# A change to a kernel

A Trainium2 kernel in raw Bass. Each change is traced through the code before it is run; then its result is given, and at the end why.

## The inputs

From the reference program:

~~~python
kernel_name = 'mk_metaformer_d1_conv_nchw256_r4_e692e5'
~~~

The reference program's inputs, by name, type and shape:

~~~text
x: float32 [16, 64, 32, 32]
L0_conv_w1: float32 [64, 64, 2, 3]
L0_conv_gamma1: float32 [64]
L0_conv_beta1: float32 [64]
L0_conv_mean1: float32 [64]
L0_conv_var1: float32 [64]
L0_conv_w2: float32 [64, 64, 2, 3]
L0_conv_gamma2: float32 [64]
L0_conv_beta2: float32 [64]
L0_conv_mean2: float32 [64]
L0_conv_var2: float32 [64]
L0_ffn_gate_w: float32 [64, 16]
L0_ffn_gate_b: float32 [16]
L0_ffn_w1: float32 [16, 64, 128]
L0_ffn_w2: float32 [16, 64, 128]
L0_ffn_w3: float32 [16, 128, 64]
~~~

## The kernel

This version passes the check below. Parts that the changes do not touch are left out, as marked.

~~~python
from contextlib import ExitStack
import concourse.bass as bass
from concourse import mybir
ALU = mybir.AluOpType
ACT = mybir.ActivationFunctionType
AX = mybir.AxisListType
F32 = mybir.dt.float32
F32R = mybir.dt.float32r
BF16 = mybir.dt.bfloat16
F16 = mybir.dt.float16
U32 = mybir.dt.uint32
I32 = mybir.dt.int32
P = 128
# ... lines 14 to 17 left out
LEAST_WEIGHT = 2.0 ** -30
EXPONENT_BITS = 0x7F800000
LINES = 20
# ... lines 21 to 29 left out
AT_WEIGHT, AT_TOKEN, ROW = 64, 68, 72
NOWHERE = 1 << 20
def metaformer_kernel(nc, x, w1, gamma1, beta1, mean1, var1, w2, gamma2, beta2, mean2, var2,
                      gate_w, gate_b, ffn_w1, ffn_w2, ffn_w3, out):
    B, C, H, W = x.shape
    E, D, HID = ffn_w1.shape
    _, _, KH, KW = w1.shape
    HW = H * W
    PAIRS = B // 2
    CW = 512
    CH = HW // CW
    ROWS = CW // W
    TPC = CW // P
    TILES = 2 * CH * TPC
    TOKENS = B * HW
    PAGES = TOKENS // P + LINES - 1
    BY = 4
    GROUPS = -(-PAGES // BY)
    STRIDE = 2 * D
    PAYLOADS = 4
    LOADS = 8
# ... lines 51 to 56 stand in the diff
    out_pairs = out.rearrange("(q two) c h w -> q (two c) (h w)", two=2)
    pages = nc.dram_tensor("pages", [GROUPS * BY * P, ROW], F32, kind="Internal").ap()
    results = nc.dram_tensor("results", [TOKENS, D], F32, kind="Internal").ap()
    with ExitStack() as ctx:
        def sb(name, shape, dt):
            return ctx.enter_context(nc.sbuf_tensor(name, shape, dt))
        def bank(name, cols=CW):
            return ctx.enter_context(nc.psum_tensor(name, [P, cols], F32))
        def sem(name):
            return ctx.enter_context(nc.semaphore(name))
        ident = sb("ident", [P, P], F32)
# ... lines 68 to 98 left out
        page_row_int = sb("page_row_int", [P, 2], I32)
        page_row = sb("page_row", [P, 2], F32)
# ... lines 101 to 108 left out
        largest = sb("largest", [P, 3], F32)
        largest_of = sb("largest_of", [3, 1], F32)
        largest_on = sb("largest_on", [3, 3], F32)
        three_ones = sb("three_ones", [3, P], F32)
# ... lines 113 to 115 left out
        x_in = [sb(f"x_in{i}", [P, HW], F32) for i in range(2)]
# ... lines 117 to 124 left out
        x_ln = sb("x_ln", [P, HW], F32)
        bn_sum = sb("bn_sum", [P, HW], F32)
# ... lines 127 to 150 left out
        left_int = sb("left_int", [P, LINES], I32)
        left_b = sb("left_b", [P, LINES], BF16)
        full = sb("full", [P, LINES], F32)
        begun = [sb(f"begun{i}", [P, LINES], F32) for i in range(2)]
        added = sb("added", [P, LINES], F32)
        opened = sb("opened", [P, PAIRS, 1 + LINES], F32)
        reached = sb("reached", [P, 2, PAIRS * (1 + LINES)], F32)
# ... lines 158 to 163 stand in the diff
        roster = sb("roster", [P, 2, PER_LINE], I32)
        all_one = sb("all_one", [P, LINES], F32)
        offset = sb("offset", [P, LINES], F32)
        base = sb("base", [P, LINES], F32)
        back = sb("back", [P, LINES], F32)
        base_old = sb("base_old", [P, LINES], F32)
        page_in = [sb(f"page_in{i}", [P, BY, D + ROW], F32) for i in range(LOADS)]
        xs_hi = [sb(f"xs_hi{i}", [P, CW], F32R) for i in range(2)]
        xs_lo = [sb(f"xs_lo{i}", [P, CW], F32R) for i in range(2)]
        act_s = [xc[:, i * CW:(i + 1) * CW] for i in range(2)]
        scaled = [sq[:, CW:HW], branch1[:, CW:HW]]
        hidden = [sb(f"hidden{i}", [P, CW], F32) for i in range(2)] + [sq[:, 0:CW]]
        late = branch1[:, 0:CW].bitcast(F16)
        hidden_hi = [sb(f"hidden_hi{i}", [P, CW], F16) for i in range(2)] + [late[:, 0:CW]]
# ... lines 178 to 184 stand in the diff
        small = bank("small")
        lines = bank("lines")
        cen = [up[0][:, c * CW:(c + 1) * CW] for c in range(CH)]
# ... lines 188 to 193 stand in the diff
        table_link = sem("table_link")
        bn_in, gate_in, conv_in, down_in = sem("bn_in"), sem("gate_in"), sem("conv_in"), sem("down_in")
        up_in = [sem(f"up_in{m}") for m in range(2)]
        x_loaded = [sem(f"x_loaded{i}") for i in range(2)]
        blanked = sem("blanked")
        pool_made, dve_made, tables_made = sem("pool_made"), sem("dve_made"), sem("tables_made")
# ... lines 200 to 205 stand in the diff
        guessed = [sem(f"guessed{n}") for n in range(2)]
        refined = [sem(f"refined{n}") for n in range(2)]
        weights_placed = sem("weights_placed")
        widened, norm_ready, x_ln_ready = sem("widened"), sem("norm_ready"), sem("x_ln_ready")
        conv1_ready, relu1_ready, conv1_read = sem("conv1_ready"), sem("relu1_ready"), sem("conv1_read")
        conv2_ready, conv2_read, relu_ready, x2_ready = sem("conv2_ready"), sem("conv2_read"), sem("relu_ready"), sem("x2_ready")
        centered2, squared2, copied2 = sem("centered2"), sem("squared2"), sem("copied2")
        var2_ready, var2_read, rstd2_ready = sem("var2_ready"), sem("var2_read"), sem("rstd2_ready")
        turned_ready, channels_ready = sem("turned_ready"), sem("channels_ready")
        gate_ready, gate_read, route_link = sem("gate_ready"), sem("gate_read"), sem("route_link")
        gap_ready, gap_done = sem("gap_ready"), sem("gap_done")
        chosen_ready, chosen_turned, chosen_read = sem("chosen_ready"), sem("chosen_turned"), sem("chosen_read")
        counts_ready, hot_ready, ranks_ready, slots_ready = sem("counts_ready"), sem("hot_ready"), sem("ranks_ready"), sem("slots_ready")
        scattered = [sem(f"scattered{i}") for i in range(PAYLOADS)]
        page_loaded = [sem(f"page_loaded{i}") for i in range(LOADS)]
        rows_turned, xs_hi_ready, xs_ready = sem("rows_turned"), sem("xs_hi_ready"), sem("xs_ready")
        up_ready, silu_done, hidden_done = sem("up_ready"), sem("silu_done"), sem("hidden_done")
        scaled_done = sem("scaled_done")
        hidden_turned, hi_done, lo_done = sem("hidden_turned"), sem("hi_done"), sem("lo_done")
        down_done, low_read, result_ready = sem("down_done"), sem("low_read"), sem("result_ready")
        returned = [sem(f"returned{i}") for i in range(LOADS)]
        result_loaded = [sem(f"result_loaded{q}") for q in range(PAIRS)]
        last_loaded = [sem(f"last_loaded{c}") for c in range(CH)]
        back_ready, back_read = sem("back_ready"), sem("back_read")
        stored = [sem(f"stored{i}") for i in range(OUTS)]
        PM_IDENT, PM_MEAN, PM_GATE, PM_TABLES, PM_BN = 3, 8, 11, 18, 19
        DM_CENTER, DM_ZEROS, DM_TWICE, DM_EPS, DM_ALL = 5, 8, 10, 12, 15
        WM_LARGEST, WM_SCALES = 4, 10
        block = ctx.enter_context(nc.Block())
        def cols(c):
            return slice(c * CW, (c + 1) * CW)
# ... lines 237 to 245 stand in the diff
            def load(q):
                if q >= 2:
                    sp.wait_ge(x2_ready, CH * (q - 1))
                sp.dma_start(x_in[q % 2][:, :], x_pairs[q]).then_inc(x_loaded[q % 2], 16)
            load(0)
            sp.dma_start(conv_raw[0:C, :], w1.rearrange("o c i j -> o (c i j)")).then_inc(conv_in, 16)
            sp.dma_start(conv_raw[C:P, :], w2.rearrange("o c i j -> o (c i j)")).then_inc(conv_in, 16)
            for i, v in enumerate((gamma1, beta1, mean1, var1, gamma2, beta2, mean2, var2)):
                sp.dma_start(bn_rows[i:i + 1, :], v.rearrange("(one c) -> one c", one=1)).then_inc(bn_in, 16)
            sp.wait_ge(pool_made, PM_GATE)
            for half in range(2):
                sp.dma_start(gate_mat[half * D:(half + 1) * D, half, :], gate_w).then_inc(gate_in, 16)
            sp.dma_start(gate_bias[:, :], gate_b.partition_broadcast(P)).then_inc(gate_in, 16)
            load(1)
            for m, w in enumerate((ffn_w1, ffn_w2)):
                for half in range(2):
                    sp.dma_start(up_raw[half * D:(half + 1) * D, m, :, :],
                                 w.rearrange("e d h -> d e h")).then_inc(up_in[m], 16)
            sp.dma_start(down_raw[:, :, :], ffn_w3.rearrange("e h d -> h e d")).then_inc(down_in, 16)
            for q in range(2, PAIRS):
                load(q)
# ... lines 267 to 287 stand in the diff
                    if g == groups_of_pair(q) + 3 + LOADS:
                        result_store(q)
            def all_returned(groups):
                for i in range(LOADS):
                    sp.wait_ge(returned[i], 16 * sum(pages_of(g) for g in range(i, groups, LOADS)))
# ... lines 293 to 305 stand in the diff
        @block.gpsimd
        def _(pool):
            pool.memset(ident[:, :], 0.0).then_inc(pool_made, 1)
            pool.memset(mean_mat[:, :], 0.0).then_inc(pool_made, 1)
            pool.wait_ge(pool_made, 2)
            pool.affine_select(out=ident[:, :], in_=ident[:, :], compare_op=ALU.not_equal, fill=1.0,
                               base=0, pattern=[[-1, P]], channel_multiplier=1).then_inc(pool_made, 1)
            for half in range(2):
                pool.wait_ge(pool_made, PM_IDENT + half)
# ... lines 315 to 325 left out
            pool.iota(rank_int[:, :], [[-1, E]], base=E, channel_multiplier=0).then_inc(pool_made, 1)
            pool.wait_ge(pool_made, PM_GATE)
            pool.iota(place_int[:, :], [[0, 1]], base=0, channel_multiplier=1).then_inc(pool_made, 1)
            pool.iota(counted[:, :], [[1, 8]], base=0, channel_multiplier=0).then_inc(pool_made, 1)
            pool.iota(token_int[:, :], [[1, TILES]], base=0, channel_multiplier=TILES).then_inc(pool_made, 1)
            pool.memset(upper[:, :], 1.0).then_inc(pool_made, 1)
            pool.wait_ge(pool_made, 15)
            pool.affine_select(out=upper[:, :], in_=upper[:, :], compare_op=ALU.is_gt, fill=0.0,
                               base=0, pattern=[[1, P]], channel_multiplier=-1).then_inc(pool_made, 1)
            pool.iota(line_int[:, :], [[1, LINES]], base=1, channel_multiplier=0).then_inc(pool_made, 1)
            pool.iota(page_row_int[:, :], [[P * P, 2]], base=0, channel_multiplier=P).then_inc(pool_made, 1)
            pool.wait_ge(dve_made, DM_EPS)
            pool.tensor_tensor(bn_tmp[:, :, 0:1], bn_tmp[:, :, 0:1],
                               minus_half[:, 0:2].unsqueeze(2), ALU.pow).then_inc(pool_made, 1)
            for j in range(PER_LINE):
                for l in range(LINES):
                    pool.memset(expert_of[:, j, l:l + 1], float(expert_on(l, j) * STRIDE)).then_inc(experts_set, 1)
            pool.wait_ge(blanked, 64)
            def scatter(q):
                pool.wait_ge(channels_ready, CH * (q + 1))
                pool.wait_ge(slots_ready, q + 1)
                for t in range(TILES):
                    pool.indirect_dma_start(
                        out=pages, out_offset=bass.IndirectOffsetOnAxis(ap=slot_int[q % PAYLOADS][:, t:t + 1], axis=0),
                        in_=payload[q % PAYLOADS][:, t, :], in_offset=None)\
                        .then_inc(scattered[q % PAYLOADS], 16)
            for q in range(PAIRS):
                scatter(q)
            for n in range(PAGES):
# ... lines 355 to 360 stand in the diff
                    in_=result[g % LOADS][:, k, :], in_offset=None,
                    bounds_check=TOKENS - 1, oob_is_err=False).then_inc(returned[g % LOADS], 16)
        @block.scalar
        def _(act):
# ... lines 365 to 401 left out
            def wide(c, q):
# ... lines 403 to 405 left out
                half = TILES // 2
# ... lines 407 to 445 left out
            def make_hi(m):
                if m == 0:
                    act.wait_ge(blanked, 64)
                    act.wait_ge(up_in[0], 32)
                else:
                    act.wait_ge(weights_made, WM_SCALES)
                if m == 0:
                    act.activation(up_w[:, :, 0, :], up_raw[:, 0, :, :], ACT.Copy).then_inc(hi_made, 1)
                elif m == 1:
                    act.activation(up_w[:, :, 1, :], up_raw[:, 1, :, :], ACT.Copy, scale=scales[:, 0:1])\
                        .then_inc(hi_made, 1)
                else:
                    act.activation(down_w[:, :, 0:D], down_raw[:, :, :], ACT.Copy, scale=scales[:, 1:2])\
                        .then_inc(hi_made, 1)
            act.wait_ge(dve_made, DM_ZEROS)
            for t in range(PAIRS + 3):
# ... lines 462 to 485 left out
                        relu(c, s)
                if a < PAIRS:
                    root(0, a)
                    for c in range(CH):
# ... lines 490 to 497 stand in the diff
                    act.wait_ge(up_ready, BY * (g - 1))
                width = pages_of(g) * P
                act.activation(xs_hi[g % 2][:, 0:width], small[:, 0:width], ACT.Copy).then_inc(xs_hi_ready, 1)
            def silu(n):
# ... lines 502 to 505 left out
                act.activation(act_s[n % 2].rearrange("p (j h) -> p j h", j=PER_LINE), gates, ACT.Silu)\
                    .then_inc(silu_done, 1)
# ... lines 508 to 513 left out
            def hidden_high(n):
# ... lines 515 to 517 left out
                act.activation(hidden_hi[n % 3][:, :], turn[n % 2][:, :], ACT.Copy).then_inc(hi_done, 1)
            def low_copy(g):
                n = pages_of(g)
                act.wait_ge(down_done, BY * g + n)
                if g >= 2:
                    act.wait_ge(result_ready, g - 1)
                both = lines[:, :].rearrange("p (n a d) -> p n a d", n=BY, a=2)
                act.activation(low_sum[g % 2][:, 0:n, :], both[:, 0:n, 1, :], ACT.Copy).then_inc(low_read, 1)
# ... lines 526 to 535 left out
            for q in range(EARLY, PAIRS):
                for c in range(CH):
                    act.wait_ge(back_read, CH * q + c + 1)
                    act.dma_start(out_pairs[q][:, cols(c)], out_sb[q % OUTS][:, cols(c)]).then_inc(stored[q % OUTS], 16)
        @block.tensor
        def _(pe):
# ... lines 542 to 552 left out
            def center(c, q):
# ... lines 554 to 559 left out
                for half in range(2):
                    at = slice(c * CW + half * CW // 2, c * CW + (half + 1) * CW // 2)
# ... lines 562 to 564 left out
            def center2(c, q):
# ... lines 566 to 569 left out
                for half in range(2):
                    at = slice(c * CW + half * CW // 2, c * CW + (half + 1) * CW // 2)
# ... lines 572 to 653 left out
            for t in range(PAIRS + 3):
# ... lines 655 to 658 left out
                if 0 <= s < PAIRS:
                    if s == 0:
                        pe.wait_ge(weights_made, 1)
# ... lines 662 to 682 left out
                if a < PAIRS:
                    if a == 0:
                        pe.wait_ge(pool_made, PM_GATE)
                        pe.wait_ge(dve_made, DM_TWICE + 1)
                        pe.wait_ge(weights_made, 1)
                    variance(0, a)
                if r >= 0:
                    if r == 0:
                        pe.wait_ge(tables_made, 12)
                    count(r)
                if a < PAIRS:
                    for c in range(CH):
# ... lines 695 to 702 stand in the diff
                    last = pe.transpose(small[:, k * P:(k + 1) * P], page_in[g % LOADS][:, k, 0:2 * D], ident[:, :])
                last.then_inc(rows_turned, 1)
            def experts_of(n):
                _, values = nc.values_load_multi_w_load_instructions(
                    roster[n % P:n % P + 1, n // P, :],
                    engines=[mybir.EngineType.PE], min_val=0, max_val=(E - 1) * STRIDE,
                    skip_runtime_bounds_check_because="the offsets are sums of one of a line's experts and zeros")
# ... lines 710 to 724 left out
            def turn_hidden(n):
# ... lines 726 to 729 left out
                if n + 1 in back_step:
                    q, c = back_step[n + 1]
                    pe.wait_ge(back_read, CH * q + c + 1)
# ... lines 733 to 736 left out
            def down_product(n, experts):
# ... lines 738 to 743 left out
                at = k * 2 * D
                for j, e in enumerate(experts):
                    pe.matmul(lines[:, at:at + 2 * D], hidden_hi[n % 3][:, j * P:(j + 1) * P],
                              weights[:, bass.ds(e, 2 * D)], start=(j == 0), stop=False, skip_group_check=True)
                    last = pe.matmul(lines[:, at:at + D], hidden_lo[n % 3][:, j * P:(j + 1) * P],
                                     weights[:, bass.ds(e, D)], start=False, stop=(j == PER_LINE - 1),
                                     skip_group_check=True)
                last.then_inc(down_done, 1)
            def turn_back(c, q, target):
                pe.wait_ge(result_loaded[q] if q < PAIRS - 1 else last_loaded[c], 16)
# ... lines 754 to 767 stand in the diff
            experts = {0: experts_of(0)}
            for n in range(PAGES + LAG):
                if n < PAGES:
                    up_product(n, experts[n])
                if n % BY == 1 and n // BY + 1 < GROUPS:
                    turn_rows(n // BY + 1)
# ... lines 774 to 777 left out
                if n in back_step:
                    q, c = back_step[n]
                    pe.wait_ge(lo_done, n - 2)
                    turn_back(c, q, turn[(n - 1) % 2])
                if 0 <= n - LAG < PAGES:
# ... lines 783 to 788 stand in the diff
            dve.memset(warm[:, :], 0.0).then_inc(dve_made, 1)
            dve.memset(blank, 0.0).then_inc(tables_made, 1)
            dve.wait_ge(tables_made, 1)
            dve.memset(blank[:, :, AT_TOKEN:AT_TOKEN + 1].bitcast(I32), NOWHERE).then_inc(tables_made, 1)
            dve.wait_ge(pool_made, PM_MEAN - 1)
            dve.tensor_copy(ident_b[:, :], ident[:, :]).then_inc(dve_made, 1)
            dve.tensor_tensor(center_mat[:, :], ident[:, :], mean_mat[:, :], ALU.subtract).then_inc(dve_made, 1)
# ... lines 796 to 802 left out
            def batch_norms(part):
# ... lines 804 to 808 left out
                if part == 1:
                    dve.wait_ge(bn_turned, 1)
                    dve.tensor_copy(bn_raw[:, :], turn[1][:, 0:8]).then_inc(dve_made, 1)
                    dve.wait_ge(dve_made, DM_TWICE + 1)
                    dve.tensor_scalar(bn_tmp[:, :, 0:1], raw[:, :, 3:4], EPS_BN, None, ALU.add).then_inc(dve_made, 1)
                    return
                dve.wait_ge(pool_made, PM_BN)
                dve.tensor_tensor(bn[:, :, 0:1], bn_tmp[:, :, 0:1], raw[:, :, 0:1], ALU.mult).then_inc(dve_made, 1)
                dve.wait_ge(dve_made, DM_EPS + 1)
                dve.tensor_tensor(bn_tmp[:, :, 1:2], raw[:, :, 2:3], bn[:, :, 0:1], ALU.mult).then_inc(dve_made, 1)
                dve.wait_ge(dve_made, DM_EPS + 2)
                dve.tensor_tensor(bn[:, :, 1:2], raw[:, :, 1:2], bn_tmp[:, :, 1:2], ALU.subtract).then_inc(dve_made, 1)
                dve.wait_ge(dve_made, DM_ALL)
            def place_taps():
# ... lines 823 to 826 left out
                for half in range(2):
                    rows = slice(half * C, (half + 1) * C)
                    for k in range(2):
                        last = dve.tensor_copy(conv_w[rows, k, :, rows], turned_taps[rows, :, k, :])
                last.then_inc(weights_made, 1)
            def make_tables():
                dve.wait_ge(pool_made, PM_TABLES)
                dve.tensor_copy(upper_b[:, :], upper[:, :])
                dve.memset(ones_b[:, :], 1.0)
                dve.memset(line_hot[:, TILES:TILES + 1, :], 0.0)
                dve.memset(left_b[:, :], 0.0)
                dve.memset(begun[0][:, :], 0.0)
# ... lines 839 to 845 stand in the diff
                    dve.memset(payload[i][:, :, AT_TOKEN + 1:ROW], 0.0)
                    dve.tensor_scalar(payload[i][:, :, AT_TOKEN:AT_TOKEN + 1].bitcast(I32), token_int[:, :].unsqueeze(2),
                                      i * TILES * P, None, ALU.add)
                dve.tensor_copy(counted_f[:, :], counted[:, :]).then_inc(tables_made, 1)
# ... lines 850 to 859 left out
                dve.tensor_scalar(place[:, 2:3], place[:, 4:5], 3.0, None, ALU.is_equal).then_inc(tables_made, 1)
                dve.wait_ge(tables_made, 8)
                dve.tensor_reduce(place[:, 3:4], place[:, 0:3], AX.X, ALU.add).then_inc(tables_made, 1)
# ... lines 863 to 865 left out
            def more_tables():
# ... lines 867 to 880 left out
                dve.tensor_tensor(on_tile[:, :], place[:, 5:6].to_broadcast([P, 8]), counted_f[:, :],
                                  ALU.is_equal).then_inc(link, 1)
# ... lines 883 to 886 left out
            def find_largest(m):
                if m < 2:
                    dve.wait_ge(up_in[m], 32)
                    source = up_raw[:, m, :, :].rearrange("p e h -> p (e h)")
                else:
                    dve.wait_ge(down_in, 16)
# ... lines 893 to 909 stand in the diff
                then(dve.tensor_scalar(scales[:, 1:2], scales[:, 1:2], 2.0 ** 14, None, ALU.mult), 9)
                then(dve.tensor_scalar(scales[:, :].bitcast(U32), scales[:, :].bitcast(U32), EXPONENT_BITS, None,
                                       ALU.bitwise_and), 10)
                then(dve.scalar_tensor_tensor(out=unscale[:, 0:1], in0=scales[:, 0:1], scalar=2.0, in1=scales[:, 1:2],
                                              op0=ALU.mult, op1=ALU.mult), 11)
                dve.reciprocal(unscale[:, 1:2], unscale[:, 0:1]).then_inc(weights_made, 1)
            def make_low(m):
                dve.wait_ge(hi_made, m + 1)
                if m == 0:
                    dve.tensor_tensor(up_w[D:P, :, 0, :], up_raw[D:P, 0, :, :], up_w[D:P, :, 0, :].bitcast(F32),
                                      ALU.subtract).then_inc(lo_made, 1)
                elif m == 1:
                    dve.scalar_tensor_tensor(out=up_w[D:P, :, 1, :], in0=up_raw[D:P, 1, :, :], scalar=scales[D:P, 0:1],
                                             in1=up_w[D:P, :, 1, :].bitcast(F32), op0=ALU.mult, op1=ALU.subtract)\
                        .then_inc(lo_made, 1)
                else:
                    dve.scalar_tensor_tensor(out=down_w[:, :, D:2 * D], in0=down_raw[:, :, :], scalar=scales[:, 1:2],
                                             in1=down_w[:, :, 0:D], op0=ALU.mult, op1=ALU.subtract).then_inc(lo_made, 1)
            links = 0
            def then(ins):
                nonlocal links
                links += 1
                ins.then_inc(route_link, 1)
            def settled(back=0):
                dve.wait_ge(route_link, links - back)
            def spread(a, n):
                return a.unsqueeze(2).to_broadcast([P, TILES, n])
            def x_norm(c, q):
                dve.wait_ge(norm_ready, CH * q + c + 1)
                dve.wait_ge(copied, CH * q + c + 1)
                dve.tensor_tensor(x_ln[:, cols(c)], turn[c][:, :], xc[:, cols(c)], ALU.mult).then_inc(x_ln_ready, 1)
            def conv2(c, q):
                dve.wait_ge(conv2_ready, CH * q + c + 1)
                dve.wait_ge(x_ln_ready, CH * q + c + 1)
                dve.scalar_tensor_tensor(out=bn_sum[:, cols(c)], in0=cv[c], scalar=bn[:, 1, 0:1],
                                         in1=x_ln[:, cols(c)], op0=ALU.mult, op1=ALU.add).then_inc(conv2_read, 1)
# ... lines 946 to 949 left out
            def newton(n, q):
# ... lines 951 to 954 left out
                dve.scalar_tensor_tensor(out=slack[:, n, :], in0=guess[:, n, :], scalar=-0.5, in1=guess[:, n, :],
                                         op0=ALU.mult, op1=ALU.mult).then_inc(refined[n], 1)
                dve.wait_ge(refined[n], q + 1)
                dve.scalar_tensor_tensor(out=slack[:, n, :], in0=var_ps[n], scalar=eps, in1=slack[:, n, :],
                                         op0=ALU.add, op1=ALU.mult).then_inc((var_read, var2_read)[n], 1)
                dve.wait_ge((var_read, var2_read)[n], q + 1)
                dve.scalar_tensor_tensor(out=rstd[:, n, :], in0=slack[:, n, :], scalar=1.5, in1=guess[:, n, :],
                                         op0=ALU.add, op1=ALU.mult).then_inc((rstd_ready, rstd2_ready)[n], 1)
            def channels(c, q):
                dve.wait_ge(turned_ready, CH * q + c + 1)
                dve.wait_ge(rstd2_ready, q + 1)
                if c == 0 and q >= PAYLOADS:
                    dve.wait_ge(scattered[q % PAYLOADS], 16 * TILES * (q // PAYLOADS))
                half = slice(c * TILES // 2, (c + 1) * TILES // 2)
                dve.tensor_tensor(payload[q % PAYLOADS][:, half, 0:C],
                                  turn[c][:, :].rearrange("p (t d) -> p t d", d=C),
                                  rstd[:, 1, half].unsqueeze(2).to_broadcast([P, TILES // 2, C]), ALU.mult)\
                    .then_inc(channels_ready, 1)
            def ranks():
                return first_rank[:, :].unsqueeze(1).to_broadcast([P, TILES, E])
            def top_one(n, pick):
                then(dve.tensor_reduce(best[:, n, :], logits[:, :, :], AX.X, ALU.max))
                if n == 1:
                    settled()
                    dve.tensor_tensor(gap[:, :], best[:, 0, :], best[:, 1, :], ALU.subtract).then_inc(gap_ready, 1)
# ... lines 980 to 1017 left out
            def line_parts(q):
                rows = payload[q % PAYLOADS]
# ... lines 1020 to 1023 left out
                if q >= PAYLOADS:
                    dve.wait_ge(scattered[q % PAYLOADS], 16 * TILES * (q // PAYLOADS))
                    then(dve.tensor_scalar(rows[:, :, AT_TOKEN:AT_TOKEN + 1].bitcast(I32), token_int[:, :].unsqueeze(2),
                                           q * TILES * P, None, ALU.add))
            def weights(q):
# ... lines 1029 to 1032 left out
                dve.tensor_tensor(payload[q % PAYLOADS][:, :, AT_WEIGHT:AT_WEIGHT + PER_LINE], sided[:, :, :],
                                  by_x[:, :, :], ALU.mult).then_inc(weights_placed, 1)
# ... lines 1035 to 1071 left out
            def slots(q):
# ... lines 1073 to 1082 left out
                then(dve.tensor_tensor(rank_old[:, :, :], rank_old[:, :, :], line_hot[:, 0:TILES, :], ALU.mult))
                settled()
                then(dve.tensor_reduce(slot[:, :], rank_old[:, :, :], AX.X, ALU.add))
                then(dve.tensor_copy(left_b[:, :], left_int[:, :]))
                settled(1)
                if q >= PAYLOADS:
# ... lines 1089 to 1094 stand in the diff
                    dve.wait_ge(roster_made, count)
# ... lines 1096 to 1102 stand in the diff
                step(dve.tensor_reduce(pairs_behind[:, :], reached[:, :, :].rearrange("p h (q l) -> p h q l", l=ends)
                                       [:, :, :, LINES], AX.X, ALU.add), 3)
                step(dve.scalar_tensor_tensor(out=line_of[:, :], in0=pairs_behind[:, :], scalar=-float(ends),
                                              in1=total_reached[:, :], op0=ALU.mult, op1=ALU.add), 4)
                step(dve.tensor_tensor(on_page[:, :, :], line_of[:, :].unsqueeze(2).to_broadcast([P, 2, LINES]),
                                       line_number[:, :].unsqueeze(1).to_broadcast([P, 2, LINES]), ALU.is_equal), 5)
# ... lines 1109 to 1118 left out
            batch_norms(2)
            make_tables()
            more_tables()
            for t in range(PAIRS + 4):
                a, s, b, r, z = t, t - 1, t - 2, t - 3, t - 4
# ... lines 1124 to 1132 stand in the diff
                    second_choice(r)
                if 0 <= b < PAIRS:
                    for c in range(CH):
                        channels(c, b)
                    score(b)
# ... lines 1138 to 1144 left out
                if a < PAIRS:
                    newton(0, a)
                if 0 <= r < PAIRS:
                    find_line(r)
                    line_parts(r)
# ... lines 1150 to 1161 stand in the diff
                dve.tensor_tensor(xs_lo[g % 2][:, 0:width], small[:, 0:width], xs_hi[g % 2][:, 0:width].bitcast(F32),
                                  ALU.subtract).then_inc(xs_ready, 1)
            def hide(n):
                g, k = n // BY, n % BY
                if n >= 3:
                    dve.wait_ge(hidden_turned, n - 2)
                values = up[n % 2][:, :].rearrange("p (j m h) -> p j m h", j=PER_LINE, m=2)[:, :, 1, :]
                dve.wait_ge(silu_done, n + 1)
                for j in range(SCALED, PER_LINE):
                    at = slice(j * HID, (j + 1) * HID)
# ... lines 1172 to 1176 left out
                dve.tensor_tensor(hidden[n % 3][:, 0:SCALED * HID], scaled[n % 2][:, 0:SCALED * HID],
                                  act_s[n % 2][:, 0:SCALED * HID], ALU.mult).then_inc(hidden_done, 1)
# ... lines 1179 to 1182 left out
            def add_halves(g):
                n = pages_of(g)
                dve.wait_ge(low_read, g + 1)
                if g >= LOADS:
                    dve.wait_ge(returned[g % LOADS], 16 * BY * (g // LOADS))
                both = lines[:, :].rearrange("p (n a d) -> p n a d", n=BY, a=2)
                dve.tensor_tensor(result[g % LOADS][:, 0:n, :], both[:, 0:n, 0, :], low_sum[g % 2][:, 0:n, :],
                                  ALU.add).then_inc(result_ready, 1)
            def add_input(c, q, source):
                dve.wait_ge(back_ready, CH * q + c + 1)
                if c == 0 and q >= OUTS:
                    dve.wait_ge(stored[q % OUTS], 16 * (q // OUTS))
                dve.scalar_tensor_tensor(out=out_sb[q % OUTS][:, cols(c)], in0=source, scalar=unscale[:, 1:2],
                                         in1=x2[:, q, cols(c)], op0=ALU.mult, op1=ALU.add).then_inc(back_read, 1)
# ... lines 1197 to 1231 left out
~~~

## The check

Each version is built for the chip and then run in the instruction-level simulator with its race detector on. The run must end, and the outputs must be finite and agree with the reference within bounds. A version can fail by a data race, a semaphore race, a deadlock, NaN or inf, wrong values, a read of memory that it has not written, or a refusal by the build. The simulator fills memory that was never written with NaN and refuses most reads of bytes that still belong to an earlier tile. The race detector takes semaphore waits and drains, with what follows from them, as order. Queue order serves between TensorE's matmuls and transposes, except in the row-tile case below; on another engine it does not order a compute instruction's write after an earlier compute instruction's read, whatever the distance. It also counts as data races, when nothing orders them, two engines on one PSUM bank and 32-partition quadrant, reads included; two matmuls from different row tiles of one tiling mode into one bank and quadrant; and two Pool instructions in which different Q7 cores both read or both write the same 16 partitions, the cores being counted from each operand's start partition. A wait on an engine's compute instruction covers its earlier compute instructions. Most reads of SBUF or PSUM bytes last written under another tensor's name are refused, padding included.

## Change 1, to the kernel above

~~~diff
--- before.py
+++ after.py
@@ -51,6 +51,7 @@
     OUTS = 4
     LAG = 4
     SCALED = 2
+    SOON = 16
     TAPS = [(i, j) for i in range(KH) for j in range(KW)]
     assert C == D == 64 and 2 * C == P and HID == P and CH == 2 and E == 16 and TILES == 16
     x_pairs = x.rearrange("(q two) c h w -> q (two c) (h w)", two=2)
@@ -158,6 +159,25 @@
         total_reached = sb("total_reached", [P, 2], F32)
         pairs_behind = sb("pairs_behind", [P, 2], F32)
         line_of = sb("line_of", [P, 2], F32)
+        seat_late = sb("seat_late", [P, 2], F32)
+        seat_open = sb("seat_open", [P, 2], F32)
+        seat_behind = sb("seat_behind", [P, 2], F32)
+        open_row = sb("open_row", [P, LINES], F32)
+        no_row = sb("no_row", [P, LINES], F32)
+        some_row = sb("some_row", [P, LINES], F32)
+        lower = sb("lower", [P, LINES, LINES], F32)
+        lower_count = sb("lower_count", [P, LINES], F32)
+        full_before = sb("full_before", [P, LINES], F32)
+        open_count = sb("open_count", [P, 1], F32)
+        seat_shift = sb("seat_shift", [P, 2], F32)
+        seat_full = sb("seat_full", [P, 2], F32)
+        passed = sb("passed", [P, 2, LINES], F32)
+        passed_count = sb("passed_count", [P, 2], F32)
+        page_at = sb("page_at", [P, 2], F32)
+        meets = sb("meets", [P, 2, LINES], F32)
+        open_at = sb("open_at", [P, 2], F32)
+        is_open = sb("is_open", [P, 2], F32)
+        order = sb("order", [2, P], I32)
         on_page = sb("on_page", [P, 2, LINES], F32)
         expert_on_page = sb("expert_on_page", [P, 2, PER_LINE, LINES], F32)
         roster_f = sb("roster_f", [P, 2, PER_LINE], F32)
@@ -178,7 +198,7 @@
         hidden_lo = [sb(f"hidden_lo{i}", [P, CW], F16) for i in range(2)] + [late[:, CW:2 * CW]]
         low_sum = [sb(f"low_sum{i}", [P, BY, D], F32) for i in range(2)]
         result = [sb(f"result{i}", [P, BY, D], F32) for i in range(LOADS)]
-        result_in = [x_in[i][:, :].rearrange("p (t d) -> p t d", d=D) for i in range(2)]
+        result_in = [a[:, :].rearrange("p (t d) -> p t d", d=D) for a in (*x_in, x_ln, bn_sum)]
         out_sb = [up_raw[:, i // 2, 8 * (i % 2):8 * (i % 2) + 8, :].rearrange("p e h -> p (e h)") for i in range(OUTS)]
         up = [bank(f"up{i}", 2 * CW) for i in range(2)]
         turn = [bank(f"turn{i}") for i in range(2)]
@@ -188,6 +208,7 @@
         cv = [up[1][:, c * CW:(c + 1) * CW] for c in range(CH)]
         var_ps = [small[:, n * TILES:(n + 1) * TILES] for n in range(2)]
         gate_ps = small[:, 32:32 + TILES * E]
+        largest_ps = small[:, 32 + TILES * E:CW]
         chosen_ps = lines[:, (TILES + 1) * LINES:(TILES + 1) * LINES + P].bitcast(BF16)
         count_ps = lines[:, 0:TILES * LINES].rearrange("p (t l) -> p t l", l=LINES)
         rank_ps = lines[:, 0:(TILES + 1) * LINES].rearrange("p (t l) -> p t l", l=LINES)
@@ -200,6 +221,7 @@
         taps_signed, taps_turned, bn_turned = sem("taps_signed"), sem("taps_turned"), sem("bn_turned")
         weights_made, hi_made, lo_made, reduced = sem("weights_made"), sem("hi_made"), sem("lo_made"), sem("reduced")
         spread_ready, roster_made, experts_set = sem("spread_ready"), sem("roster_made"), sem("experts_set")
+        order_link, order_turned, order_made = sem("order_link"), sem("order_turned"), sem("order_made")
         centered, signed, squared, copied = sem("centered"), sem("signed"), sem("squared"), sem("copied")
         var_ready, var_read, rstd_ready = sem("var_ready"), sem("var_read"), sem("rstd_ready")
         log_made = [sem(f"log_made{n}") for n in range(2)]
@@ -237,9 +259,9 @@
         def pages_of(g):
             return min(BY, PAGES - BY * g)
         def groups_of_pair(q):
-            return -(-(TILES * (q + 1) + LINES - 1) // BY)
-        EARLY = PAIRS - 2
-        back_step = {TILES * q + 54 + 2 * c: (q, c) for q in range(EARLY) for c in range(CH)}
+            return min(GROUPS, -(-(TILES * (q + 1) + LINES - 1 + LINES) // BY))
+        EARLY = PAIRS - 3
+        back_step = {TILES * q + 74 + 2 * c: (q, c) for q in range(EARLY) for c in range(CH)}
         last_down = {BY * g + pages_of(g) + LAG: g for g in range(GROUPS)}
         @block.sync
         def _(sp):
@@ -267,21 +289,30 @@
             def result_rows(q):
                 return results[q * TILES * P:(q + 1) * TILES * P, :].rearrange("(p t) d -> p t d", t=TILES)
             def result_load(q):
-                if q >= 2:
-                    sp.wait_ge(back_ready, CH * (q - 1))
-                sp.dma_start(result_in[q % 2], result_rows(q)).then_inc(result_loaded[q], 16)
+                if q >= 4:
+                    sp.wait_ge(back_ready, CH * (q - 3))
+                sp.dma_start(result_in[q % 4], result_rows(q)).then_inc(result_loaded[q], 16)
             def result_store(q):
                 sp.wait_ge(back_read, CH * (q + 1))
                 sp.dma_start(out_pairs[q], out_sb[q % OUTS]).then_inc(stored[q % OUTS], 16)
+            sp.wait_ge(order_made, 1)
             for i in range(PAYLOADS):
-                sp.wait_ge(scattered[i], 16 * TILES * len(range(i, PAIRS, PAYLOADS)))
+                sp.wait_ge(scattered[i], 16 * TILES * len(range(i, PAIRS - 1, PAYLOADS)))
             for g in range(GROUPS):
                 n = pages_of(g)
                 if g >= LOADS:
                     sp.wait_ge(returned[g % LOADS], 16 * BY * (g // LOADS))
-                rows = pages[g * BY * P:(g * BY + n) * P, :].rearrange("(n p) w -> p n w", p=P)
-                sp.dma_start(page_in[g % LOADS][:, 0:n, D:D + ROW], rows).then_inc(page_loaded[g % LOADS], 16)
-                sp.dma_start(page_in[g % LOADS][:, 0:n, 0:D], rows[:, :, 0:D]).then_inc(page_loaded[g % LOADS], 16)
+                if g == SOON // BY:
+                    sp.wait_ge(scattered[(PAIRS - 1) % PAYLOADS], 16 * TILES * (PAIRS // PAYLOADS))
+                first = g * BY
+                _, starts = nc.values_load_multi_w_load_instructions(
+                    order[first // P:first // P + 1, first % P:first % P + n],
+                    engines=[mybir.EngineType.SP], min_val=0, max_val=(PAGES - 1) * P,
+                    skip_runtime_bounds_check_because="the order is a permutation of the pages' first rows")
+                for k, row in enumerate(starts):
+                    at = pages[bass.ds(row, P), :]
+                    sp.dma_start(page_in[g % LOADS][:, k, D:D + ROW], at).then_inc(page_loaded[g % LOADS], 16)
+                    sp.dma_start(page_in[g % LOADS][:, k, 0:D], at[:, 0:D]).then_inc(page_loaded[g % LOADS], 16)
                 for q in range(EARLY):
                     if g == groups_of_pair(q) - 1 + LOADS:
                         result_load(q)
@@ -293,13 +324,14 @@
             for q in range(EARLY):
                 if groups_of_pair(q) + 3 + LOADS >= GROUPS:
                     result_store(q)
-            all_returned(groups_of_pair(PAIRS - 2))
-            result_load(PAIRS - 2)
-            sp.wait_ge(back_ready, CH * (PAIRS - 2))
+            for q in range(EARLY, PAIRS - 1):
+                all_returned(groups_of_pair(q))
+                result_load(q)
+            sp.wait_ge(back_ready, CH * (PAIRS - 4))
             all_returned(GROUPS)
             for c in range(CH):
                 half = slice(c * TILES // 2, (c + 1) * TILES // 2)
-                sp.dma_start(result_in[(PAIRS - 1) % 2][:, half, :], result_rows(PAIRS - 1)[:, half, :])\
+                sp.dma_start(result_in[(PAIRS - 1) % 4][:, half, :], result_rows(PAIRS - 1)[:, half, :])\
                     .then_inc(last_loaded[c], 16)
             for i in range(OUTS):
                 sp.wait_ge(stored[i], sum(16 if q < EARLY else 16 * CH for q in range(i, PAIRS, OUTS)))
@@ -355,6 +387,8 @@
                 g, k = n // BY, n % BY
                 if k == 0:
                     pool.wait_ge(result_ready, g + 1)
+                else:
+                    pool.wait_ge(silu_done, min(PAGES, BY * (g + 2) + k + 1))
                 pool.indirect_dma_start(
                     out=results, out_offset=bass.IndirectOffsetOnAxis(
                         ap=page_in[g % LOADS][:, k, D + AT_TOKEN:D + AT_TOKEN + 1].bitcast(U32), axis=0),
@@ -490,8 +524,9 @@
                         wide(c, a)
                 if r >= 0:
                     gap_tangent(r)
-            for m in range(3):
-                make_hi(m)
+                if t == PAIRS + 1:
+                    for m in range(3):
+                        make_hi(m)
             def rows_high(g):
                 act.wait_ge(rows_turned, g + 1)
                 if g >= 2:
@@ -695,8 +730,15 @@
                         norm(c, a)
                 if r >= 0:
                     rank(r)
+                if t == PAIRS - 1:
+                    pe.wait_ge(weights_made, WM_LARGEST)
+                    pe.transpose(largest_ps[0:3, 0:P], largest[:, :], ident[:, :]).then_inc(reduced, 1)
+                if t == PAIRS:
+                    pe.wait_ge(spread_ready, 2)
+                    pe.matmul(largest_ps[:, P:P + 3], three_ones[:, :], largest_on[:, :], start=True, stop=True)\
+                        .then_inc(reduced, 1)
             def turn_rows(g):
-                pe.wait_ge(page_loaded[g % LOADS], 32 * (g // LOADS + 1))
+                pe.wait_ge(page_loaded[g % LOADS], 32 * (BY * (g // LOADS) + pages_of(g)))
                 if g:
                     pe.wait_ge(xs_ready, g)
                 for k in range(pages_of(g)):
@@ -754,14 +796,12 @@
                 for t in range(TPC):
                     j = c * TPC + t
                     last = pe.transpose(target[:, t * P:(t + 1) * P],
-                                        result_in[q % 2][:, 2 * j:2 * j + 2, :].rearrange("p a d -> p (a d)"),
+                                        result_in[q % 4][:, 2 * j:2 * j + 2, :].rearrange("p a d -> p (a d)"),
                                         ident[:, :])
                 last.then_inc(back_ready, 1)
-            pe.wait_ge(weights_made, WM_LARGEST)
-            pe.wait_ge(channels_ready, CH * PAIRS)
-            pe.transpose(turn[0][0:3, 0:P], largest[:, :], ident[:, :]).then_inc(reduced, 1)
-            pe.wait_ge(spread_ready, 2)
-            pe.matmul(turn[1][:, 0:3], three_ones[:, :], largest_on[:, :], start=True, stop=True).then_inc(reduced, 1)
+            pe.wait_ge(order_link, 18)
+            pe.transpose(small[0:2, 0:P], page_at[:, :], ident[:, :]).then_inc(order_turned, 1)
+            pe.wait_ge(order_made, 1)
             pe.wait_ge(lo_made, 3)
             pe.wait_ge(roster_made, 8)
             turn_rows(0)
@@ -783,6 +823,8 @@
                     down_product(n - LAG, experts.pop(n - LAG))
             for q in range(EARLY, PAIRS):
                 for c in range(CH):
+                    if q >= EARLY + 2:
+                        pe.wait_ge(back_read, CH * (q - 2) + c + 1)
                     turn_back(c, q, up[q % 2][:, cols(c)])
         @block.vector
         def _(dve):
@@ -839,7 +881,11 @@
                 dve.memset(base[:, :], 0.0)
                 dve.memset(opened[:, :, :], 0.0)
                 dve.tensor_copy(line_number[:, :], line_int[:, :])
-                dve.tensor_copy(page_row[:, :], page_row_int[:, :])
+                dve.tensor_copy(page_row[:, :], page_row_int[:, :]).then_inc(order_link, 1)
+                dve.wait_ge(order_link, 1)
+                dve.tensor_scalar(seat_late[:, :], page_row[:, :], float(SOON * P), float(P), ALU.is_ge, ALU.mult)
+                dve.tensor_scalar(seat_behind[:, :], page_row[:, :], float(SOON * P), None, ALU.is_ge)
+                dve.tensor_scalar(seat_open[:, :], page_row[:, :], 1.0 / P, -float(SOON), ALU.mult, ALU.add)
                 dve.memset(all_one[:, :], 1.0)
                 dve.memset(three_ones[:, :], 1.0)
                 for i in range(PAYLOADS):
@@ -893,17 +939,18 @@
                     source = down_raw[:, :, :].rearrange("p e d -> p (e d)")
                 dve.tensor_reduce(largest[:, m:m + 1], source, AX.X, ALU.max, apply_absolute_value=True)\
                     .then_inc(weights_made, 1)
+            def spread_largest():
+                dve.wait_ge(reduced, 1)
+                dve.tensor_reduce(largest_of[:, :], largest_ps[0:3, 0:P], AX.X, ALU.max).then_inc(spread_ready, 1)
+                dve.wait_ge(spread_ready, 1)
+                dve.tensor_scalar(largest_on[:, :], ident[0:3, 0:3], largest_of[:, 0:1], None, ALU.mult)\
+                    .then_inc(spread_ready, 1)
             def scale_weights():
                 def then(ins, count):
                     ins.then_inc(weights_made, 1)
                     dve.wait_ge(weights_made, count)
-                dve.wait_ge(reduced, 1)
-                dve.tensor_reduce(largest_of[:, :], turn[0][0:3, 0:P], AX.X, ALU.max).then_inc(spread_ready, 1)
-                dve.wait_ge(spread_ready, 1)
-                dve.tensor_scalar(largest_on[:, :], ident[0:3, 0:3], largest_of[:, 0:1], None, ALU.mult)\
-                    .then_inc(spread_ready, 1)
                 dve.wait_ge(reduced, 2)
-                then(dve.tensor_scalar(largest[:, :], turn[1][:, 0:3], LEAST_WEIGHT, None, ALU.max), 5)
+                then(dve.tensor_scalar(largest[:, :], largest_ps[:, P:P + 3], LEAST_WEIGHT, None, ALU.max), 5)
                 then(dve.tensor_tensor(largest[:, 1:2], largest[:, 0:1], largest[:, 1:2], ALU.mult), 6)
                 then(dve.reciprocal(scales[:, :], largest[:, 1:3]), 7)
                 then(dve.tensor_scalar(scales[:, 0:1], scales[:, 0:1], 2.0 ** 14 / D ** 2, None, ALU.mult), 8)
@@ -1089,6 +1136,56 @@
                     dve.wait_ge(scattered[q % PAYLOADS], 16 * TILES * (q // PAYLOADS))
                 settled()
                 dve.tensor_copy(slot_int[q % PAYLOADS][:, :], slot[:, :]).then_inc(slots_ready, 1)
+            def order_pages():
+                links = 1
+                def then(ins):
+                    nonlocal links
+                    links += 1
+                    ins.then_inc(order_link, 1)
+                def settled(back=0):
+                    dve.wait_ge(order_link, links - back)
+                def both(a):
+                    return a[:, :].unsqueeze(1).to_broadcast([P, 2, LINES])
+                def lines_of(a):
+                    return a[:, :].unsqueeze(2).to_broadcast([P, 2, LINES])
+                has = begun[(PAIRS - 1) % 2]
+                dve.wait_ge(route_link, at_base)
+                then(dve.tensor_tensor(open_row[:, :], base[:, :], has[:, :], ALU.mult))
+                then(dve.tensor_scalar(no_row[:, :], has[:, :], -float(NOWHERE), float(NOWHERE), ALU.mult, ALU.add))
+                then(dve.tensor_reduce(open_count[:, :], has[:, :], AX.X, ALU.add))
+                settled(1)
+                then(dve.tensor_tensor(some_row[:, :], open_row[:, :], no_row[:, :], ALU.add))
+                settled()
+                then(dve.tensor_tensor(lower[:, :, :], some_row[:, :].unsqueeze(1).to_broadcast([P, LINES, LINES]),
+                                       some_row[:, :].unsqueeze(2).to_broadcast([P, LINES, LINES]), ALU.is_lt))
+                settled()
+                then(dve.tensor_reduce(lower_count[:, :], lower[:, :, :], AX.X, ALU.add))
+                then(dve.tensor_scalar(seat_shift[:, :], seat_late[:, :], open_count[:, 0:1], None, ALU.mult))
+                settled(1)
+                then(dve.scalar_tensor_tensor(out=full_before[:, :], in0=lower_count[:, :], scalar=-float(P),
+                                              in1=some_row[:, :], op0=ALU.mult, op1=ALU.add))
+                settled(1)
+                then(dve.tensor_tensor(seat_full[:, :], page_row[:, :], seat_shift[:, :], ALU.subtract))
+                settled()
+                then(dve.tensor_tensor(passed[:, :, :], both(full_before), lines_of(seat_full), ALU.is_le))
+                settled()
+                then(dve.tensor_reduce(passed_count[:, :], passed[:, :, :], AX.X, ALU.add))
+                then(dve.tensor_tensor(meets[:, :, :], both(lower_count), lines_of(seat_open), ALU.is_equal))
+                settled(1)
+                then(dve.scalar_tensor_tensor(out=page_at[:, :], in0=passed_count[:, :], scalar=float(P),
+                                              in1=seat_full[:, :], op0=ALU.mult, op1=ALU.add))
+                settled(1)
+                then(dve.tensor_tensor(meets[:, :, :], meets[:, :, :], both(open_row), ALU.mult))
+                then(dve.scalar_tensor_tensor(out=is_open[:, :], in0=seat_open[:, :], scalar=open_count[:, 0:1],
+                                              in1=seat_behind[:, :], op0=ALU.is_lt, op1=ALU.mult))
+                settled(1)
+                then(dve.tensor_reduce(open_at[:, :], meets[:, :, :], AX.X, ALU.add))
+                settled()
+                dve.copy_predicated(page_at[:, :], is_open[:, :].bitcast(U32), open_at[:, :]).then_inc(order_link, 1)
+                assert links == 17
+            def order_rows():
+                dve.wait_ge(order_turned, 1)
+                dve.tensor_copy(order[:, :], small[0:2, 0:P]).then_inc(order_made, 1)
             def make_roster():
                 def step(ins, count):
                     ins.then_inc(roster_made, 1)
@@ -1096,7 +1193,8 @@
                 ends = 1 + LINES
                 dve.wait_ge(experts_set, PER_LINE * LINES)
                 settled()
-                step(dve.tensor_tensor(reached[:, :, :], page_row[:, :].unsqueeze(2).to_broadcast([P, 2, PAIRS * ends]),
+                dve.wait_ge(order_link, 18)
+                step(dve.tensor_tensor(reached[:, :, :], page_at[:, :].unsqueeze(2).to_broadcast([P, 2, PAIRS * ends]),
                                        opened[:, :, :].rearrange("p q l -> p (q l)").unsqueeze(1)
                                        .to_broadcast([P, 2, PAIRS * ends]), ALU.is_ge), 1)
                 step(dve.tensor_reduce(total_reached[:, :], reached[:, :, :], AX.X, ALU.add), 2)
@@ -1124,9 +1222,14 @@
                 if z >= 0:
                     weights(z)
                     paging(z)
+                    if z == PAIRS - 2:
+                        at_base = links
                     slots(z)
                 if 0 <= r < PAIRS:
                     first_choice()
+                if t == 3:
+                    find_largest(1)
+                    find_largest(2)
                 if 0 <= b < PAIRS:
                     newton(1, b)
                 if 0 <= r < PAIRS:
@@ -1150,12 +1253,18 @@
                 if a < PAIRS:
                     for c in range(CH):
                         x_norm(c, a)
+                if t == 1:
+                    find_largest(0)
+                if t == PAIRS:
+                    spread_largest()
+                if t == PAIRS + 1:
+                    scale_weights()
+                    for m in range(3):
+                        make_low(m)
+                if z == PAIRS - 2:
+                    order_pages()
+                    order_rows()
             make_roster()
-            for m in range(3):
-                find_largest(m)
-            scale_weights()
-            for m in range(3):
-                make_low(m)
             def rows_low(g):
                 width = pages_of(g) * P
                 dve.wait_ge(xs_hi_ready, g + 1)
~~~

### Trace

**Step 1. The hunks in order.**
- Constants: `SOON = 16`.
- SBUF: `seat_*`, `lower`, `passed`, `meets`, `page_at` and others, plus `order` [2,128] I32.
- `result_in` grows from 2 to 4 buffers (adds `x_ln`, `bn_sum`).
- PSUM: `largest_ps` = columns 288..511 of `small`.
- Semaphores `order_link`, `order_turned`, `order_made`.
- `groups_of_pair` gains `+ LINES` and a `min`; `EARLY` goes from PAIRS-2 to PAIRS-3; `back_step` offset goes from 54 to 74.
- SP: modulo-4 result loads, scatter waits for PAIRS-1 pairs, page loads one by one at register rows, a new tail.
- Pool: a `silu_done` wait before k ≥ 1.
- ACT: `make_hi` moves into t = PAIRS+1.
- PE: largest transpose and spread move into the loop; page counts in `turn_rows`; transpose of `page_at`; extra `back_read` waits in the tail.
- DVE: seat tables, `spread_largest`, `order_pages`, `order_rows`, roster from `page_at`, `find_largest` at t = 1 and 3, scaling at PAIRS+1.

**Step 2. Sizes.** The assert gives TILES = 16, CH = 2, CW = 512, so HW = 1024. TOKENS/P = 16·PAIRS, PAGES = 16·PAIRS + 19, GROUPS = ceil(PAGES/4) = 4·PAIRS + 5. PAIRS is `B // 2`, which is 8 for the x listed above. PAIRS = 8 serves as an example: 147 pages, 37 groups.

**Step 3. `largest_ps`.** It has 224 columns; 0:128 and 128:131 fit, in one bank. Could its writes meet readers of `small`? The PE transpose follows `rank(r)` at t = PAIRS-1, and DVE reads at the end of t = PAIRS. The lines that place variance 2 and the gate on PE and ACT are left out, so full exclusion cannot be shown here. A later `start=True` clears only bits of the bank, not data, as the Trainium skill says in "PSUM — Partial Sum Buffer", so the transposed values survive in between.

**Step 4. Weight counts.** `weights_made` is 1 after the taps, 2 after `find_largest(0)` at t = 1, and 4 at t = 3, before the PE wait for 4 at t = PAIRS-1 in the example. DVE then waits `reduced` 1 at t = PAIRS, PE waits `spread_ready` 2, DVE waits `reduced` 2 at t = PAIRS+1, and ACT's `make_hi(1)` waits 10, which `scale_weights` gives before DVE waits `hi_made`. The printed chain has no cycle.

**Step 5. `order_pages` links.** From 1: open_row 2, no_row 3, open_count 4, some_row 5, lower 6, lower_count 7, seat_shift 8, full_before 9, seat_full 10, passed 11, passed_count 12, meets 13, page_at 14, meets 15, is_open 16, open_at 17, then the predicated copy 18. The assert on 17 holds. Is each read covered? some_row waits 3; full_before waits 7; seat_full waits 8; page_at waits 12; the second meets waits 13; open_at waits 15; the copy waits 17. All producers lie at or below those values. `seat_*` was written before the later DVE wait `tables_made` 8, which covers it.

**Step 6. The permutation.** Seats 0..15 take the first sixteen pages that are not open. Seats 16 and up take the open ones in ascending row, then the rest. A never-begun line gets 2^20 and matches no active open seat. `seat_full + P·passed_count` is the k-th page outside the open set. Integers stay within 2^20, exact in fp32. This assumes `base` is a page's first row; its update is left out.

**Step 7. Scatter waits.** With PAIRS = 8, SP waits 512, 512, 512, 256, and at g = 4 `scattered[3]` ≥ 512. Could pair 7 help meet the 256? `slots(7)` itself waits `scattered[3]` ≥ 256 before pair 7 is released, so no.

**Step 8. Pool's new wait.** Page n = 4g+k needs silu of page n+8. SP's load of group g needs return of group g-8, which needs silu up to page 4g-21, in group g-6, already loaded. No cycle.

**Step 9. Result loads.** In the group loop:
`if g == groups_of_pair(q) - 1 + LOADS: result_load(q)` for q in range(EARLY).
Now groups_of_pair(q) = ceil((16(q+1) + 39)/4) = 4q + 14. The trigger is g = 4q + 21.
- q = 0: g = 21, hit.
- q = 3: g = 33, hit when GROUPS = 37.
- q = EARLY-1 = PAIRS-4: g = 4·PAIRS + 5 = GROUPS. The loop ends at GROUPS-1.

For PAIRS = 8, q = 4: ceil(119/4) = 30, 30 - 1 + 8 = 37, while g runs 0..36. The equality never holds. The `min(GROUPS, …)` does not bite, as 30 < 37.

Does something later issue it? After the loop stand `all_returned`, then the loop over EARLY, which calls only `result_store(q)`, then `for q in range(EARLY, PAIRS - 1)` with `result_load(q)` for 5 and 6, then the last pair's halves for 7. The printed lines run without gap from the group loop to that tail. `result_load(4)` is absent.

The previous numbers check the reading: groups 4q + 9, trigger 4q + 16, last q = PAIRS-3, g = 4·PAIRS + 4 = GROUPS-1, just hit.

**Step 10. Who waits.** `back_step` holds 16·4 + 74 = 138 → (4, 0), and n = 138 lies in range(151). There PE runs `turn_back(0, 4, …)`, whose first line is `pe.wait_ge(result_loaded[q] …, 16)`. `result_loaded[4]` is incremented only by `result_load(4)`, so it stays 0. PE stops, `back_ready` stays 8, `back_read` stays 8. SP's post-loop store takes q = 4, since 30+3+8 ≥ 37, and waits `back_read` ≥ 10. DVE cannot proceed past `add_input` for that pair. Nothing frees them. The relation is the same for every PAIRS that reaches this path.

**Step 11. The tail.** The added `back_read` waits there and the result loads through `x_ln` and `bn_sum` lie beyond the stop and decide nothing.

**Step 12. Weighing.** The missing result load for pair PAIRS-4 is certain on every schedule. The sharing of `small` is only possible, because its placement lines are hidden. The forecast is a hang, with PE waiting on a semaphore that no instruction increments.

Verdict before the run: it deadlocks (chance of passing: 3 in 100).

### Result

The version deadlocked.

~~~text
DeadlockException: Deadlock detected!
simulate(): machine quiescent with 13 timeline(s) still parked — deadlock:
  Core 0: PE is stuck at I-14358 (Matmult, kernel.py:798): result_loaded4 (Sem207) is 0 and must be >= 16. Nothing found on this core adds to it.
  Core 0: ACT is stuck at I-4241 (EventSemaphore, just before kernel.py:541): up_ready (Sem185) is 139 and must be >= 140. PE I-14410 (Matmult, kernel.py:764) would add 1, but comes 27 instructions after I-14358, where PE is stuck; 7 more instructions would add to it.
  Core 0: DVE is stuck at I-17439 (EventSemaphore, just before kernel.py:1304): back_ready (Sem213) is 8 and must be >= 9. PE I-14361 (Matmult, kernel.py:798) would add 1, but comes 3 instructions after I-14358, where PE is stuck; 7 more instructions would add to it.
  Core 0: PL is stuck at I-2422 (RegisterMove, just before kernel.py:392): silu_done (Sem186) is 139 and must be >= 140. ACT I-4242 (Activation, kernel.py:541) would add 1, but comes 1 instruction after I-4241, where ACT is stuck; 7 more instructions would add to it.
  Core 0: SP is stuck at I-1346 (DMACopy, kernel.py:297): back_read (Sem214) is 8 and must be >= 10. DVE I-17440 (TensorScalarPtr, 
~~~

## Trying a fix

Steps 9 and 10 found this: `result_loaded4` is 0 with nothing adding to it, and PE, SP (`back_read` 8, needs 10) and the others park. The repair must issue pair 4's load after the group loop, before its store, once groups 0 to 29 have returned.

~~~diff
--- before.py
+++ after.py
@@ -323,4 +323,7 @@
                     sp.wait_ge(returned[i], 16 * sum(pages_of(g) for g in range(i, groups, LOADS)))
             for q in range(EARLY):
+                if groups_of_pair(q) - 1 + LOADS >= GROUPS:
+                    all_returned(groups_of_pair(q))
+                    result_load(q)
                 if groups_of_pair(q) + 3 + LOADS >= GROUPS:
                     result_store(q)
~~~

Only pair 4 meets the new test, 37 >= 37, so each early pair loads once. Its wait needs group 29 back, which asks for `silu_done` 128, below the 139 reached. SP's earlier store of pair 3 needs `back_read` 8, already reached. No semaphore or space is added. The remaining risk is the tail, unseen so far: loads through `x_ln` and `bn_sum`, and `up` reused by pairs 5 and 7, or a race reported late. Chance of passing: 80 in 100.

The patched version passed the check.

The run confirms the patch: pair 4's load is issued, the tail runs to its end and no late race is reported; the patched version was not run on a chip. It cures the fault and gives up no part of the change. SP reaches this load only after the group loop and pair 3's store wait, so the loop's loads stay as they were; its `all_returned` waits for groups 0 to 29 alone.

## Why change 1 failed

The deciding rule comes from the code: a `wait_ge` for more than the semaphore's value is met only if some instruction adds to it, and the only source of `result_loaded[4]` is `result_load(4)`. Before the change the last early pair's trigger fell exactly on the loop's last trip, so no early pair's load was left for the code after it.

A chip would hang as well: the Trainium skill's "Debugging Trainium Hangs" lists unsatisfiable semaphore waits as a cause.

The trace in hindsight. The forecast of a deadlock was right, by the real cause. Steps 9 and 10 decided it, and both hold against the message.

Step 2 took PAIRS = 8 as an example; the message bears it out, for `up_ready` stands at 139 with 1 + 7 additions to come, which gives 147 pages. Step 3 rested on left-out lines about `small`, and step 6 on the left-out update of `base`. The patched version keeps both parts unchanged, so the check raises nothing against them. Step 11 holds only for the tail's loads through `x_ln` and `bn_sum`, those of pairs 6 and 7: pairs 2 and 3 had been loaded through these buffers before the stop, as `back_ready` at 8 shows.

To carry over. When a change shifts a formula that triggers an operation by equality inside a loop, or shifts the loop's range, compute the trigger for each index against the loop's trips, and check that other code issues every operation that a wait needs and no trip reaches.
